# A change to a kernel

A Trainium2 kernel in raw Bass. Each change is traced through the code before it is run; then its result is given, and at the end why.

## The inputs

From the reference program:

~~~python
kernel_name = 'mk_flamingo_gated_d1_seqx_r4_b26ce0'
~~~

The reference program's inputs, by name, type and shape:

~~~text
x: float32 [32, 256, 256]
ctx_512: float32 [32, 77, 128]
g_xattn: float32 [1]
g_ffn: float32 [1]
L0_xattn_Wq: float32 [256, 256]
L0_xattn_bq: float32 [256]
L0_xattn_Wk: float32 [128, 256]
L0_xattn_bk: float32 [256]
L0_xattn_Wv: float32 [128, 256]
L0_xattn_bv: float32 [256]
L0_xattn_Wo: float32 [256, 256]
L0_xattn_bo: float32 [256]
L0_ffn_router: float32 [256, 8]
L0_ffn_experts_gate: float32 [8, 256, 128]
L0_ffn_experts_up: float32 [8, 256, 128]
L0_ffn_experts_down: float32 [8, 128, 256]
L0_ffn_shared_gate: float32 [256, 256]
L0_ffn_shared_up: float32 [256, 256]
L0_ffn_shared_down: float32 [256, 256]
~~~

## The kernel

This version passes the check below. Parts that the changes do not touch are left out, as marked.

~~~python
from contextlib import ExitStack
import concourse.bass as bass
from concourse import mybir
F32 = mybir.dt.float32
F32R = mybir.dt.float32r
U32 = mybir.dt.uint32
ALU = mybir.AluOpType
ACT = mybir.ActivationFunctionType
AX = mybir.AxisListType
P = 128
B, S, D = 32, 256, 256
LK, DC = 77, 128
HEADS, DK = 16, 16
NG, HPG = 4, 4
GW = HPG * LK
LE = LK + LK % 2
NB = -(-GW // P)
REST = GW - (NB - 1) * P
TPB = S // P
KD = D // P
E, DE, DS = 8, 128, 256
NCH = DS // P + E
NSH = DS // P
FW = NCH * P
PAIR = 2 * S
TPP = PAIR // P
NPAIR = B * S // PAIR
EPS = 1e-5
PEEL = 5
N_SMALL = 10
SCALE = DK ** -0.5
class Step:
    def __init__(self, k, off):
        self.k, self.off = k, off
    @property
    def index(self):
        return self.k * 2 + self.off
    @property
    def parity(self):
        return self.off % 2
    def plus(self, n):
        return Step(self.k, self.off + n)
    def count(self, per, n):
        return self.k * (2 * per) + (per * self.off + n)
def reach(eng, sem, step, per, n):
    if isinstance(step.k, int):
        if step.count(per, n) > 0:
            eng.wait_ge(sem, step.count(per, n))
    else:
        assert per * step.off + n > 0, "a register may hold zero"
        eng.wait_ge(sem, step.count(per, n))
def landed(eng, sems, step, n=1):
    value = step.k * (16 * n) + (step.off // 2 + 1) * (16 * n)
    if isinstance(step.k, int):
        if value > 0:
            eng.wait_ge(sems[step.parity], value)
    else:
        assert step.off // 2 + 1 > 0, "a register may hold zero"
        eng.wait_ge(sems[step.parity], value)
def f32(ap):
    return ap.bitcast(F32)
def build(nc, x, ctx_in, g_xattn, g_ffn, Wq, bq, Wk, bk, Wv, bv, Wo, bo, router,
          e_gate, e_up, e_down, s_gate, s_up, s_down, ident_in, mask_in, iota_in, out):
    with ExitStack() as ctx:
        def sb(name, shape, dt=F32):
            return ctx.enter_context(nc.sbuf_tensor(name, shape, dt))
        def sem(name):
            return ctx.enter_context(nc.semaphore(name))
# ... lines 69 to 97 left out
        xT = sb("xT", [P, 2, KD, S], F32R)
        cT = sb("cT", [P, 2, 2, NB * P], F32R)
        qf = sb("qf", [P, KD, S])
        qst = sb("qst", [P, NG, S], F32R)
        kt = sb("kt", [P, NG, LK])
        kt2 = sb("kt2", [P, 2, NG, LK], F32R)
        kbd = sb("kbd", [P, 2, NG, LK, HPG], F32R)
        vm = sb("vm", [P, NB * NG, HPG, DK])
        vbd = sb("vbd", [P, NB * NG, 2, HPG * DK], F32R)
        pr = sb("pr", [P, 2, TPB, NG, GW])
        mx = sb("mx", [P, 2, HEADS // 2])
        den = sb("den", [P, TPB, HEADS])
        rden = sb("rden", [P, TPB, HEADS])
        pT = sb("pT", [P, 2, NB * NG, S], F32R)
        otmp = sb("otmp", [64, KD, 2 * S])
        of = sb("of", [P, KD, S])
# ... lines 114 to 117 left out
        def over_pr(*dims):
            n = 1
            for d in dims:
                n *= d
            taken[0] += n
            flat = pr[:].rearrange("p a t g n -> p (a t g n)")[:, taken[0] - n:taken[0]]
            names = "abc"[:len(dims)]
            return flat.rearrange(f"p ({' '.join(names)}) -> p {' '.join(names)}", **dict(zip(names, dims))) \
                if len(dims) > 1 else flat
        x1p = over_pr(2, TPP, D)
        xh2 = over_pr(TPP, D)
# ... lines 129 to 131 left out
        top = over_pr(TPP, 8)
        topi = over_pr(TPP, 8).bitcast(U32)
        topf = over_pr(TPP, 8)
        ex = over_pr(TPP, E)
        hot = over_pr(2, TPP, E)
        esum = over_pr(TPP)
        einv = over_pr(TPP)
        coef = over_pr(2, TPP, E)
        h2 = pT[:].rearrange("p a b c -> p (a b c)")[:, 0:4 * PAIR].rearrange("p (a b c) -> p a b c", a=2, b=2)
        psS = ctx.enter_context(nc.psum_tensor("psS", [P, 4, 512], F32))
        psT = ctx.enter_context(nc.psum_tensor("psT", [P, 2, 512], F32))
        psM = ctx.enter_context(nc.psum_tensor("psM", [P, 2, 512], F32))
        x1_dram = nc.dram_tensor("x1_scratch", (B * S, D), F32, kind="Internal").ap()
        (w_in, w_hi, w_lo, w_zero, w_gain, w_bias, w_bvwo) = map(sem, (
            "w_in", "w_hi", "w_lo", "w_zero", "w_gain", "w_bias", "w_bvwo"))
        w_stage = [sem("w_stage0"), sem("w_stage1")]
        a_x = [sem("a_in0"), sem("a_in1")]
        a_res = [sem("a_res0"), sem("a_res1")]
        a_st = [sem("a_st0"), sem("a_st1")]
        (a_stat, a_mv, a_eps, a_rstd, a_xh, a_xTp, a_xThi, a_xTlo, a_cTp, a_cThi, a_cTlo, a_q, a_qf, a_qhi,
         a_qlo, a_k, a_kt, a_kthi, a_ktlo, a_kbhi, a_kblo, a_s, a_mx, a_sub, a_exp, a_den, a_rden, a_pn,
         a_pTp, a_pThi, a_pTlo, a_o, a_otmp, a_of, a_ohi, a_olo, a_v, a_vm, a_vhi, a_vlo, a_wo,
         a_xb, a_x1) = [sem("a_" + n) for n in (
            "stat mv eps rstd xh xTp xThi xTlo cTp cThi cTlo q qf qhi qlo k kt kthi ktlo kbhi kblo s mx "
            "sub exp den rden pn pTp pThi pTlo o otmp of ohi olo v vm vhi vlo wo xb x1").split()]
# ... lines 157 to 165 left out
        rows = lambda w: w.rearrange("(k p) n -> p k n", p=P)
        one = lambda t, i: t[:, i].rearrange("p a b -> p (a b)") if len(t.shape) == 4 else t[:, i]
        jobs = [([(rows(Wq), 0, (KD, D))], lambda i: one(wq, i), KD * D),
                ([(Wk.rearrange("p (g n) -> p g n", g=NG), 64 * r, (NG, P, 64)) for r in range(2)],
                 lambda i: one(wk, i), NG * P),
                ([(Wv, 0, None)], lambda i: wv[:, i], D),
                ([(rows(Wo), 0, (KD, D))], lambda i: one(wo, i), KD * D),
                ([(rows(router), 0, (KD, E))], lambda i: wr[:, i, :, 0:E], KD * E)]
        for w_s, w_e, target in ((s_gate, e_gate, wg), (s_up, e_up, wu)):
            for k in range(KD):
                jobs.append(([(w_s[k * P:(k + 1) * P, :], 0, None),
                              (w_e[:, k * P:(k + 1) * P, :].rearrange("e p d -> p e d"), DS, (E, DE))],
                             lambda i, k=k, target=target: target[:, i, k, :], FW))
        for h in range(2):
            n0, n1 = (0, 5) if h == 0 else (5, NCH)
            parts = ([(rows(s_down), 0, (NSH, D))] if h == 0 else [])
            m0 = NSH if h == 0 else n0
            parts.append((e_down[m0 - NSH:n1 - NSH].rearrange("e p d -> p e d"), (m0 - n0) * D, (n1 - m0, D)))
            jobs.append((parts, lambda i, n0=n0, n1=n1: wd[:, i, n0:n1, :].rearrange("p a b -> p (a b)"),
                         (n1 - n0) * D))
        def staged(n):
            parts, target, width = jobs[n]
            v = stage[n % 2][:, 0:width]
            return v.rearrange("p (a b) -> p a b", a=KD) if n == 4 else v
        job_parts = [sum(len(j[0]) for j in jobs[n % 2:n + 1:2]) for n in range(len(jobs))]
        @block.sync
        def _(sp):
            def load_x(b):
                reach(sp, a_xh, b, 1, -1)
                reach(sp, a_cTp, b, 1, -1)
                sp.dma_start(xin[:, b.parity], x[b.index].rearrange("(t p) d -> p t d", p=P)
                             ).then_inc(a_x[b.parity], 16)
                sp.dma_start(cin[:, b.parity], ctx_in[b.index]).then_inc(a_x[b.parity], 16)
            def load_res(b):
                reach(sp, a_xb, b, 1, -1)
                sp.dma_start(xres[:, b.parity], x[b.index].rearrange("(t p) d -> p t d", p=P)
                             ).then_inc(a_res[b.parity], 16)
            def store_x1(b):
                reach(sp, a_x1, b, 1, 1)
                sp.dma_start(x1_dram[bass.ds(b.index * S, S), :].rearrange("(t p) d -> p t d", p=P),
                             x1b[:, b.parity]).then_inc(a_st[b.parity], 16)
            def load_x1(p):
                landed(sp, b_st, p.plus(-2))
                sp.dma_start(x1p[:, p.parity],
                             x1_dram[bass.ds(p.index * PAIR, PAIR), :].rearrange("(t p) d -> p t d", p=P)
                             ).then_inc(b_x[p.parity], 16)
            def store_out(p):
                reach(sp, b_acc, p, NCH - NSH + 1, NCH - NSH + 1)
                sp.dma_start(out[bass.ds(p.index * PAIR, PAIR), :].rearrange("(t p) d -> p t d", p=P),
                             x1p[:, p.parity]).then_inc(b_st[p.parity], 16)
# ... lines 216 to 226 left out
            for n, (parts, target, width) in enumerate(jobs):
                if n >= 2:
                    sp.wait_ge(w_lo, n - 1)
                for src, at, dims in parts:
# ... lines 231 to 233 left out
                    elif len(dims) == 2:
                        dst = dst[:, at:at + dims[0] * dims[1]].rearrange("p (a b) -> p a b", a=dims[0])
                    else:
                        dst = dst[:, 0:dims[0] * dims[1]].rearrange("p (a b) -> p a b", a=dims[0])[
                            :, :, at:at + dims[2]]
                    sp.dma_start(dst, src).then_inc(w_stage[n % 2], 16)
            load_x(Step(0, 1))
            def iteration(i):
                last = isinstance(i.k, int)
                if not last or i.off + 2 < B:
                    load_x(i.plus(2))
                if not last or 1 <= i.off <= B:
                    load_res(i.plus(-1))
                if not last or i.off >= 2:
                    store_x1(i.plus(-2))
            for i in range(PEEL):
# ... lines 250 to 260 left out
            with sp.Fori(0, (NPAIR - 2) // 2) as k:
                for off in (1, 2):
                    load_x1(Step(k, off + 1))
                    store_out(Step(k, off))
            store_out(Step(0, NPAIR - 1))
            landed(sp, b_st, Step(0, NPAIR - 2))
            landed(sp, b_st, Step(0, NPAIR - 1))
        @block.tensor
        def _(pe):
            mm = nc.tensor.matmul
            def scores(i, steps):
                for s in steps:
                    t, hh = s // 2, s % 2
                    if s == 0:
                        reach(pe, a_qhi, i, 1, 1)
                        reach(pe, a_qlo, i, 2, 2)
                        reach(pe, a_kbhi, i, 1, 1)
                        reach(pe, a_kblo, i, 1, 1)
                    reach(pe, a_sub, i, 4, s - 1)
                    for g2 in range(2):
                        g = 2 * hh + g2
                        for part in range(2):
                            last = mm(psS[:, 2 * (s % 2) + g2, 0:GW], qst[:, g, t * P:(t + 1) * P],
                                      kbd[:, part, g].rearrange("p k j -> p (k j)"),
                                      start=(part == 0), stop=(part == 1))
                    last.then_inc(a_s, 1)
            def out_proj(i):
                reach(pe, a_ohi, i, 1, 1)
                reach(pe, a_olo, i, 1, 1)
                reach(pe, a_pTlo, i, 6, 6)
                for t in range(TPB):
                    n = 0
                    for m in range(KD):
                        for a, w in ((0, 0), (0, 1), (1, 0)):
                            last = mm(psT[:, 1, t * D:(t + 1) * D], oT[:, a, m, t * P:(t + 1) * P],
                                      wo[:, w, m, :], start=(n == 0), stop=(n == 5))
                            n += 1
                last.then_inc(a_wo, 1)
            def turn_x(b):
                reach(pe, a_xh, b, 1, 1)
                reach(pe, a_otmp, b, 1, -2)
                reach(pe, a_of, b, 1, -2)
                for k in range(KD):
                    for t in range(TPB):
                        last = nc.tensor.transpose(psM[:, 0, k * S + t * P:k * S + (t + 1) * P],
                                                   xh[:, t, k * P:(k + 1) * P], ident[:])
                last.then_inc(a_xTp, 1)
                landed(pe, a_x, b, 2)
                nc.tensor.transpose(psM[:, 1, 0:LK], cin[:, b.parity], ident[0:LK, 0:LK]).then_inc(a_cTp, 1)
            def queries(b):
                reach(pe, a_xThi, b, 1, 1)
                reach(pe, a_xTlo, b, 1, 1)
                for m in range(KD):
                    n = 0
                    for k in range(KD):
                        for w, a in ((0, 0), (1, 0), (0, 1)):
                            last = mm(psM[:, 0, m * S:(m + 1) * S], wq[:, w, k, m * P:(m + 1) * P],
                                      xT[:, a, k, :], start=(n == 0), stop=(n == 5))
                            n += 1
                last.then_inc(a_q, 1)
            def keys(b):
                reach(pe, a_cThi, b, 1, 1)
                reach(pe, a_cTlo, b, 1, 1)
                for g in range(NG):
                    for n, (w, a) in enumerate(((0, 0), (1, 0), (0, 1))):
                        last = mm(psM[:, 1, g * LE:(g + 1) * LE], wk[:, w, g, :], cT[:, b.parity, a, 0:LE * HPG:HPG],
                                  start=(n == 0), stop=(n == 2))
                last.then_inc(a_k, 1)
            def values(b):
                reach(pe, a_cThi, b, 1, 1)
                reach(pe, a_cTlo, b, 1, 1)
                reach(pe, a_pTlo, b.plus(-1), 6, 6)
                for blk in range(NB):
                    for n, (a, w) in enumerate(((0, 0), (0, 1), (1, 0))):
                        last = mm(psT[:, blk // 2, (blk % 2) * D:(blk % 2 + 1) * D],
                                  cT[:, b.parity, a, blk * P:(blk + 1) * P], wv[:, w, :], start=(n == 0), stop=(n == 2))
                last.then_inc(a_v, 1)
            def turn_p(b, steps):
                for s in steps:
                    t, blk = s // NB, s % NB
                    rows_of = P if blk < NB - 1 else REST
                    if blk == 0:
                        reach(pe, a_pn, b, 2, t + 1)
                    if s == 0:
                        reach(pe, a_vm, b, 1, 1)
                    if s == 1:
                        reach(pe, a_x1, b, 1, 0)
                    if s >= 2 and blk < NB - 1:
                        reach(pe, a_pTlo, b, 6, s - 1)
                    for g in range(NG):
                        if blk == NB - 2 and g == NG - 1:
                            reach(pe, a_pTlo, b, 6, s)
                        last = nc.tensor.transpose(psT[0:rows_of, s % 2, g * P:(g + 1) * P],
                                                   pr[:, b.parity, t, g, blk * P:blk * P + rows_of], ident[:])
                    last.then_inc(a_pTp, 1)
            def attend(b):
                reach(pe, a_pThi, b, 6, 6)
                reach(pe, a_pTlo, b, 6, 6)
                reach(pe, a_vhi, b, 1, 1)
                reach(pe, a_vlo, b, 1, 1)
                for g in range(NG):
                    n = 0
                    for blk in range(NB):
                        for part in range(2):
                            last = mm(psM[:, g // 2, (g % 2) * S:(g % 2 + 1) * S],
                                      vbd[:, blk * NG + g].rearrange("p a b -> p (a b)"),
                                      pT[:, part, blk * NG + g, :], start=(n == 0), stop=(n == 2 * NB - 1))
                            n += 1
                last.then_inc(a_o, 1)
            def iteration(i):
                inner = not isinstance(i.k, int)
                now, nxt = inner or i.off < B, inner or i.off + 1 < B
                past, out_of = inner or 1 <= i.off <= B, inner or i.off >= 2
                if now:
                    scores(i, (0, 1))
                if nxt:
                    turn_x(i.plus(1))
                if out_of:
                    out_proj(i.plus(-2))
                if past:
                    turn_p(i.plus(-1), (0, 1))
                if now:
                    scores(i, (2,))
                if nxt:
                    queries(i.plus(1))
                if past:
                    turn_p(i.plus(-1), (2,))
                if now:
                    scores(i, (3,))
                if nxt:
                    keys(i.plus(1))
                if past:
                    turn_p(i.plus(-1), (3, 4, 5))
                    read = i.plus(1) if nxt else Step(0, B - 1)
                    reach(pe, a_qf, read, 1, 1)
                    reach(pe, a_kt, read, 1, 1)
                    attend(i.plus(-1))
                if now:
                    values(i)
            pe.wait_ge(w_lo, 2)
            pe.wait_ge(w_hi, 2)
            pe.wait_ge(w_in, 16 * N_SMALL)
            pe.wait_ge(w_lo, len(jobs))
            pe.wait_ge(w_bias, 2)
            n = 0
            for m in range(KD):
                for a, w in ((0, 0), (0, 1), (1, 0)):
                    last = mm(psT[:, 0, 0:D], bv_b[:, a, m, :], wo[:, w, m, :], start=(n == 0), stop=(n == 5))
                    n += 1
            last.then_inc(w_bvwo, 1)
# ... lines 411 to 420 left out
            def transposes(p):
                reach(pe, b_xh, p, 1, 1)
                reach(pe, b_lg, p, 1, 0)
                for k in range(KD):
                    for t in range(TPP):
                        last = nc.tensor.transpose(psM[:, k, t * P:(t + 1) * P],
                                                   xh2[:, t, k * P:(k + 1) * P], ident[:])
                    last.then_inc(b_xTp, 1)
            def route(p):
                reach(pe, b_xThi, p, 2, 2)
                reach(pe, b_xTlo, p, 2, 2)
                n = 0
                for k in range(KD):
                    for w, a in ((0, 0), (1, 0), (0, 1)):
                        last = mm(psM[:, 0, :], wr[:, w, k, :], x2T[:, p.parity, a, k, :],
                                  start=(n == 0), stop=(n == 5))
                        n += 1
                last.then_inc(b_lgp, 1)
            def route_back(p):
                if isinstance(p.k, int):
                    reach(pe, b_lgT, p, 1, 1)
                for t in range(TPP):
                    last = nc.tensor.transpose(psM[:, 1, t * E:(t + 1) * E], lgT[:, t * P:(t + 1) * P],
                                               ident[0:E, 0:E])
                last.then_inc(b_lgt, 1)
            def gate_up(p, m):
                c = m % 2
                reach(pe, b_h, p, NCH, m - 1)
                for w2, base, done in ((wg, 0, b_g), (wu, 1, b_u)):
                    n = 0
                    for k in range(KD):
                        for w, a in ((0, 0), (1, 0), (0, 1)):
                            last = mm(psS[:, 2 * c + base, :], w2[:, w, k, m * P:(m + 1) * P],
                                      x2T[:, p.parity, a, k, :], start=(n == 0), stop=(n == 5))
                            n += 1
                    last.then_inc(done, 1)
            def down(p, m, ahead=False):
# ... lines 458 to 474 left out
                last.then_inc(b_y, 1)
            def pair(p, prep, nxt):
                for m in range(NCH):
                    if m + 1 < NCH:
# ... lines 479 to 498 left out
        def _(act):
# ... lines 500 to 506 left out
            def front_x(b):
                reach(act, a_xTp, b, 1, 1)
                reach(act, a_q, b, 1, 0)
                nc.scalar.copy(xT[:, 0].rearrange("p a b -> p (a b)"), psM[:, 0, :]).then_inc(a_xThi, 1)
                reach(act, a_cTp, b, 1, 1)
                reach(act, a_v, b, 1, -1)
                nc.scalar.copy(cT[:, b.parity, 0, 0:GW].rearrange("p (k j) -> p k j", j=HPG),
                               psM[:, 1, 0:LK].unsqueeze(2).broadcast_to([P, LK, HPG])).then_inc(a_cThi, 1)
            def front_q(b):
                reach(act, a_q, b, 1, 1)
                reach(act, a_qlo, b, 2, 0)
                for m in range(KD):
                    last = nc.scalar.activation(qf[:, m, :], psM[:, 0, m * S:(m + 1) * S], ACT.Identity,
                                                bias=bq_c[:, m:m + 1])
                last.then_inc(a_qf, 1)
            def front_qhi(b):
                reach(act, a_s, b, 4, 0)
                reach(act, a_qf, b, 1, 1)
                for r in range(2):
                    rs = slice(64 * r, 64 * r + 64)
                    last = nc.scalar.copy(qst[rs, r::2, :], qf[rs, :, :])
                last.then_inc(a_qhi, 1)
            def front_k(b):
                reach(act, a_kt, b, 1, 1)
                reach(act, a_kbhi, b, 1, 0)
                nc.scalar.copy(kt2[:, 0], kt[:]).then_inc(a_kthi, 1)
            def front_kb(b):
                reach(act, a_ktlo, b, 1, 1)
                reach(act, a_s, b, 4, 0)
                for j in range(HPG):
                    last = nc.scalar.activation(kbd[:, 1, :, :, j], f32(kt2[:, 1]), ACT.Copy,
                                                scale=mask[:, 0, j:j + 1])
                last.then_inc(a_kblo, 1)
            def exps(i, s):
                t, hh = s // 2, s % 2
                reach(act, a_sub, i, 4, s + 1)
                v = pr[:, i.parity, t, 2 * hh:2 * hh + 2, :]
                nc.scalar.activation(v, v, ACT.Exp, scale=SCALE).then_inc(a_exp, 1)
            def turned(b, steps):
                for s in steps:
                    t, blk = s // NB, s % NB
                    rs = slice(0, P if blk < NB - 1 else REST)
                    reach(act, a_pTp, b, 6, s + 1)
                    if s == 0:
                        reach(act, a_o, b, 1, 0)
                    nc.scalar.copy(pT[rs, 0, NG * blk:NG * (blk + 1), t * P:(t + 1) * P],
                                   psT[rs, s % 2, :].rearrange("p (g n) -> p g n", g=NG)).then_inc(a_pThi, 1)
            def attended(b):
                reach(act, a_o, b, 1, 1)
                reach(act, a_of, b, 1, 0)
                nc.scalar.copy(otmp[:], psM[64:P, :, :]).then_inc(a_otmp, 1)
            def attend_hi(b):
                reach(act, a_of, b, 1, 1)
                reach(act, a_wo, b, 1, 0)
                nc.scalar.copy(oT[:, 0], of[:]).then_inc(a_ohi, 1)
            def values(b):
                reach(act, a_vm, b, 1, 1)
                reach(act, a_o, b, 1, 0)
                nc.scalar.copy(vbd[:, :, 0, :], vm[:].rearrange("p a j d -> p a (j d)")).then_inc(a_vhi, 1)
            def iteration(i):
                inner = not isinstance(i.k, int)
                now, nxt, past = inner or i.off < B, inner or i.off + 1 < B, inner or 1 <= i.off <= B
                if now:
                    exps(i, 0)
                    exps(i, 1)
                if nxt:
                    front_x(i.plus(1))
                if past:
                    turned(i.plus(-1), (0, 1))
                if now:
                    exps(i, 2)
                if nxt:
                    front_q(i.plus(1))
                if past:
                    turned(i.plus(-1), (2,))
                if now:
                    exps(i, 3)
                if nxt:
                    front_k(i.plus(1))
                if past:
                    turned(i.plus(-1), (3,))
                if nxt:
                    front_qhi(i.plus(1))
                    front_kb(i.plus(1))
                if past:
                    turned(i.plus(-1), (4, 5))
                    attended(i.plus(-1))
                if now:
                    values(i)
                if past:
                    attend_hi(i.plus(-1))
            act.wait_ge(w_zero, 5)
            front_x(Step(0, 0))
            front_q(Step(0, 0))
            front_k(Step(0, 0))
            front_qhi(Step(0, 0))
            front_kb(Step(0, 0))
            for i in range(PEEL):
                iteration(Step(0, i))
            with act.Fori(0, (B - 3 - PEEL) // 2) as k:
                iteration(Step(k, PEEL))
                iteration(Step(k, PEEL + 1))
            for i in range(B - 3, B + 2):
                iteration(Step(0, i))
            def hi(p):
                for k in range(KD):
                    reach(act, b_xTp, p, 2, k + 1)
                    nc.scalar.copy(x2T[:, p.parity, 0, k, :], psM[:, k, :]).then_inc(b_xThi, 1)
            def logits(p):
                reach(act, b_lgp, p, 1, 1)
                reach(act, b_lgt, p, 1, 0)
                nc.scalar.copy(lgT[:], psM[0:E, 0, :]).then_inc(b_lgT, 1)
            def exp(p):
                reach(act, b_sub, p, 1, 1)
                nc.scalar.activation(ex[:], ex[:], ACT.Exp).then_inc(b_exp, 1)
            def chunk(p, m):
                reach(act, b_g, p, NCH, m + 1)
                reach(act, b_h, p, NCH, m - 1)
                nc.scalar.activation(sil[m % 2], psS[:, 2 * (m % 2), :], ACT.Silu).then_inc(b_sil, 1)
                reach(act, b_h, p, NCH, m + 1)
                reach(act, b_y, p, NCH, m - 1)
                nc.scalar.copy(h2[:, m % 2, 0, :], hf[:, m % 2, :]).then_inc(b_hhi, 1)
            def pair(p, prep):
                for m in range(NCH):
                    chunk(p, m)
                    if prep and m == 4:
                        hi(p.plus(1))
                    if prep and m == 5:
                        logits(p.plus(1))
                    if prep and m == 7:
                        exp(p.plus(1))
            hi(Step(0, 0))
# ... lines 639 to 646 left out
        def _(dve):
            V = nc.vector
# ... lines 649 to 658 left out
            def stats_of(b, src, done):
                for t in range(TPB):
                    V.bn_stats(stats[:, t, :], src[:, t, :]).then_inc(a_stat, 1)
                reach(dve, a_stat, b, TPB, TPB)
                V.memset(gate[:, 0:1], 0.0)
                for t in range(TPB):
                    last = V.bn_aggr(mv[:, t, :], stats[:, t, :])
                last.then_inc(done, 1)
            def norm_stats(b):
                landed(dve, a_x, b, 2)
                stats_of(b, xin[:, b.parity], a_mv)
            def norm(b):
                reach(dve, a_rstd, b, 1, 1)
                reach(dve, a_mv, b, 1, 1)
                reach(dve, a_xTp, b, 1, 0)
                for t in range(TPB):
                    last = V.tensor_scalar(xh[:, t, :], xin[:, b.parity, t, :], mv[:, t, 0:1], rstd[:, t:t + 1],
                                           ALU.subtract, ALU.mult)
                last.then_inc(a_xh, 1)
            def split_weights():
                for n, (parts, target, width) in enumerate(jobs):
                    dve.wait_ge(w_hi, n + 1)
                    V.tensor_tensor(target(1), staged(n), f32(target(0)), ALU.subtract
                                    ).then_inc(w_lo, 1)
                dve.wait_ge(w_lo, len(jobs))
            def shift(i, s):
                t, hh = s // 2, s % 2
                reach(dve, a_s, i, 4, s + 1)
                bank = psS[:, 2 * (s % 2):2 * (s % 2) + 2, 0:GW]
                reach(dve, a_sub, i, 4, s - 1)
                V.tensor_reduce(mx[:, s % 2, :], bank.rearrange("p g (k j) -> p g j k", j=HPG), AX.X, ALU.max
                                ).then_inc(a_mx, 1)
                reach(dve, a_mx, i, 4, s + 1)
                if s == 0:
                    reach(dve, a_pTp, i, 6, -6)
                V.tensor_tensor(
                    pr[:, i.parity, t, 2 * hh:2 * hh + 2, :].rearrange("p g (k j) -> p g k j", j=HPG),
                    bank.rearrange("p g (k j) -> p g k j", j=HPG),
                    mx[:, s % 2, :].rearrange("p (g j) -> p g j", g=2).unsqueeze(2).broadcast_to([P, 2, LK, HPG]),
                    ALU.subtract).then_inc(a_sub, 1)
            def sums(i, t):
                reach(dve, a_exp, i, 4, 2 * t + 2)
                reach(dve, a_rden, i, 2, t - 1)
                V.tensor_reduce(den[:, t, :], pr[:, i.parity, t].rearrange("p g (k j) -> p g j k", j=HPG),
                                AX.X, ALU.add).then_inc(a_den, 1)
                reach(dve, a_den, i, 2, t + 1)
                reach(dve, a_pn, i, 2, t - 1)
                V.reciprocal(rden[:, t, :], den[:, t, :]).then_inc(a_rden, 1)
            def residual(i):
                reach(dve, a_wo, i, 1, 1)
                reach(dve, a_xb, i, 1, 1)
                landed(dve, a_st, i.plus(-2))
                V.scalar_tensor_tensor(x1b[:, i.parity].rearrange("p a b -> p (a b)"), psT[:, 1, :],
                                       gains[:, 2:3], xbias[:].rearrange("p a b -> p (a b)"),
                                       ALU.mult, ALU.add).then_inc(a_x1, 1)
            def front(b):
                reach(dve, a_xThi, b, 1, 1)
                V.tensor_tensor(xT[:, 1].rearrange("p a b -> p (a b)"), psM[:, 0, :],
                                f32(xT[:, 0]).rearrange("p a b -> p (a b)"), ALU.subtract).then_inc(a_xTlo, 1)
                reach(dve, a_cThi, b, 1, 1)
                V.tensor_tensor(cT[:, b.parity, 1, 0:GW].rearrange("p (k j) -> p k j", j=HPG),
                                psM[:, 1, 0:LK].unsqueeze(2).broadcast_to([P, LK, HPG]),
                                f32(cT[:, b.parity, 0, 0:GW]).rearrange("p (k j) -> p k j", j=HPG), ALU.subtract
                                ).then_inc(a_cTlo, 1)
            def front_k(b):
                reach(dve, a_k, b, 1, 1)
                reach(dve, a_kthi, b, 1, 0)
                reach(dve, a_ktlo, b, 1, 0)
                V.tensor_tensor(kt[:], psM[:, 1, 0:NG * LE].rearrange("p (g k) -> p g k", g=NG)[:, :, 0:LK],
                                bk_c[:].unsqueeze(2).broadcast_to([P, NG, LK]), ALU.add).then_inc(a_kt, 1)
                reach(dve, a_kthi, b, 1, 1)
                reach(dve, a_kt, b, 1, 1)
                reach(dve, a_kblo, b, 1, 0)
                V.tensor_tensor(kt2[:, 1], kt[:], f32(kt2[:, 0]), ALU.subtract).then_inc(a_ktlo, 1)
            def turned(b, steps):
                for s in steps:
                    t, blk = s // NB, s % NB
                    rs = slice(0, P if blk < NB - 1 else REST)
                    reach(dve, a_pThi, b, 6, s + 1)
                    V.tensor_tensor(pT[rs, 1, NG * blk:NG * (blk + 1), t * P:(t + 1) * P],
                                    psT[rs, s % 2, :].rearrange("p (g n) -> p g n", g=NG),
                                    f32(pT[rs, 0, NG * blk:NG * (blk + 1), t * P:(t + 1) * P]), ALU.subtract
                                    ).then_inc(a_pTlo, 1)
            def attended(b):
                reach(dve, a_otmp, b, 1, 1)
                reach(dve, a_ohi, b, 1, 0)
                reach(dve, a_olo, b, 1, 0)
                for r in range(2):
                    last = V.tensor_tensor(of[64 * r:64 * r + 64, :, :], psM[0:64, :, r * S:(r + 1) * S],
                                           otmp[:, :, r * S:(r + 1) * S], ALU.add)
                last.then_inc(a_of, 1)
            def values(b):
                reach(dve, a_v, b, 1, 1)
                reach(dve, a_vlo, b, 1, 0)
                V.tensor_tensor(vm[:], psT[:].rearrange("p a b -> p (a b)")[:, 0:NB * D].rearrange(
                                    "p (a j d) -> p a j d", j=HPG, d=DK),
                                mask[:, 1].unsqueeze(1).unsqueeze(3).broadcast_to([P, NB * NG, HPG, DK]), ALU.mult
                                ).then_inc(a_vm, 1)
            def iteration(i):
                inner = not isinstance(i.k, int)
                now, nxt = inner or i.off < B, inner or i.off + 1 < B
                past, out_of = inner or 1 <= i.off <= B, inner or i.off >= 2
                after = inner or i.off + 2 < B
                if now:
                    shift(i, 0)
                    shift(i, 1)
                if nxt:
                    front(i.plus(1))
                if out_of:
                    residual(i.plus(-2))
                if past:
                    turned(i.plus(-1), (0,))
                if now:
                    shift(i, 2)
                if past:
                    turned(i.plus(-1), (1,))
                if now:
                    shift(i, 3)
                if past:
                    turned(i.plus(-1), (2,))
                if nxt:
                    front_k(i.plus(1))
                if past:
                    turned(i.plus(-1), (3,))
                if now:
                    sums(i, 0)
                if past:
                    turned(i.plus(-1), (4,))
                if now:
                    sums(i, 1)
                if past:
                    turned(i.plus(-1), (5,))
                if after:
                    norm_stats(i.plus(2))
                if past:
                    attended(i.plus(-1))
                if after:
                    norm(i.plus(2))
                if now:
                    values(i)
            norm_stats(Step(0, 0))
            norm(Step(0, 0))
            split_weights()
            dve.wait_ge(w_zero, 5)
            dve.wait_ge(w_gain, 1)
            dve.wait_ge(w_bvwo, 1)
            V.tensor_tensor(bo_g[:], psT[:, 0, 0:D], bo_g[:], ALU.add).then_inc(w_bias, 1)
            dve.wait_ge(w_bias, 3)
            V.tensor_scalar(bo_g[:], bo_g[:], gains[:, 2:3], None, ALU.mult).then_inc(w_bias, 1)
            front(Step(0, 0))
            norm_stats(Step(0, 1))
            front_k(Step(0, 0))
            norm(Step(0, 1))
# ... lines 812 to 818 left out
            def stats2(p):
                landed(dve, b_x, p)
                for t in range(TPP):
                    V.bn_stats(stats[:, t, :], x1p[:, p.parity, t, :]).then_inc(b_stat, 1)
                reach(dve, b_stat, p, TPP, TPP)
                V.memset(gate[:, 1:2], 0.0)
                for t in range(TPP):
                    last = V.bn_aggr(mv[:, t, :], stats[:, t, :])
                last.then_inc(b_mv, 1)
            def norm2(p):
                reach(dve, b_rstd, p, 1, 1)
                reach(dve, b_mv, p, 1, 1)
                reach(dve, b_xTp, p, 2, 0)
                for t in range(TPP):
                    last = V.tensor_scalar(xh2[:, t, :], x1p[:, p.parity, t, :], mv[:, t, 0:1], rstd[:, t:t + 1],
                                           ALU.subtract, ALU.mult)
                last.then_inc(b_xh, 1)
            def lo(p):
                for k in range(KD):
                    reach(dve, b_xThi, p, 2, k + 1)
                    V.tensor_tensor(x2T[:, p.parity, 1, k, :], psM[:, k, :], f32(x2T[:, p.parity, 0, k, :]),
                                    ALU.subtract).then_inc(b_xTlo, 1)
            def top2(p):
                reach(dve, b_lgt, p, 1, 1)
                V.tensor_copy(lg[:], psM[:, 1, 0:TPP * E].rearrange("p (t e) -> p t e", t=TPP)).then_inc(b_lg, 1)
                reach(dve, b_lg, p, 1, 1)
                V.memset(gate[:, 2:3], 0.0)
# ... lines 846 to 862 left out
            def coefs(p):
# ... lines 864 to 875 left out
                reach(dve, b_cf, p, 2, 1)
                V.tensor_scalar(coef[:, p.parity], ex[:], gains[:, 3:4], None, ALU.mult).then_inc(b_cf, 1)
            def hidden(p, m):
                c = m % 2
                reach(dve, b_sil, p, NCH, m + 1)
                reach(dve, b_u, p, NCH, m + 1)
                reach(dve, b_hlo, p, NCH, m - 1)
                V.tensor_tensor(hf[:, c, :], psS[:, 2 * c + 1, :], sil[c], ALU.mult).then_inc(b_h, 1)
                reach(dve, b_hhi, p, NCH, m + 1)
                V.tensor_tensor(h2[:, c, 1, :], hf[:, c, :], f32(h2[:, c, 0, :]), ALU.subtract
                                ).then_inc(b_hlo, 1)
            def add_up(p, m):
# ... lines 888 to 901 left out
                last.then_inc(b_acc, 1)
            def pair(p, prep, nxt):
                for m in range(NCH):
                    if m + 1 < NCH:
                        hidden(p, m + 1)
                    elif nxt:
                        hidden(p.plus(1), 0)
                    add_up(p, m)
                    if prep and m == 1:
                        stats2(p.plus(1))
                    if prep and m == 2:
                        norm2(p.plus(1))
                    if prep and m == 3:
                        lo(p.plus(1))
                    if prep and m == 5:
                        top2(p.plus(1))
                    if prep and m == 7:
                        coefs(p.plus(1))
            stats2(Step(0, 0))
# ... lines 921 to 931 left out
        def _(pool):
            G = nc.gpsimd
            def inv_std(step, n, mv_done, eps_done, rstd_done):
                reach(pool, mv_done, step, 1, 1)
                G.tensor_tensor(rstd[:, 0:n], mv[:, 0:n, 1], eps[:, 0:n], ALU.add).then_inc(eps_done, 1)
                reach(pool, eps_done, step, 1, 1)
                G.tensor_tensor(rstd[:, 0:n], rstd[:, 0:n], half_neg[:, 0:n], ALU.pow).then_inc(rstd_done, 1)
            def normalise(i, t):
                reach(pool, a_rden, i, 2, t + 1)
                for g2 in range(0, NG, 2):
                    v = pr[:, i.parity, t, g2:g2 + 2].rearrange("p g (k j) -> p g k j", j=HPG)
                    last = G.tensor_tensor(v, v, rden[:, t, HPG * g2:HPG * (g2 + 2)].rearrange("p (g j) -> p g j", g=2
                                           ).unsqueeze(2).broadcast_to([P, 2, LK, HPG]), ALU.mult)
                last.then_inc(a_pn, 1)
            def bias(b):
                landed(pool, a_res, b)
                reach(pool, a_x1, b, 1, 0)
                G.tensor_tensor(xbias[:], xres[:, b.parity], bo_g[:].unsqueeze(1).broadcast_to([P, TPB, D]),
                                ALU.add).then_inc(a_xb, 1)
            def front(b):
                reach(pool, a_qhi, b, 1, 1)
                reach(pool, a_s, b, 4, 0)
                reach(pool, a_pn, b, 2, -1)
                for r in range(2):
                    rs, ro = slice(64 * r, 64 * r + 64), slice(64 * (1 - r), 64 * (1 - r) + 64)
                    G.tensor_tensor(qst[ro, r::2, :], qf[rs, :, :], f32(qst[rs, r::2, :]), ALU.subtract
                                    ).then_inc(a_qlo, 1)
                    reach(pool, a_qlo, b, 2, r + 1)
                reach(pool, a_kthi, b, 1, 1)
                G.tensor_tensor(kbd[:, 0].rearrange("p g k j -> p (g k) j"),
                                f32(kt2[:, 0]).rearrange("p g k -> p (g k)").unsqueeze(2).broadcast_to([P, NG * LK, HPG]),
                                mask[:, 0].unsqueeze(1).broadcast_to([P, NG * LK, HPG]), ALU.mult
                                ).then_inc(a_kbhi, 1)
            def attend(b):
                reach(pool, a_ohi, b, 1, 1)
                G.tensor_tensor(oT[:, 1], of[:], f32(oT[:, 0]), ALU.subtract).then_inc(a_olo, 1)
            def values(b):
                reach(pool, a_vhi, b, 1, 1)
                G.tensor_tensor(vbd[:, :, 1, :], vm[:].rearrange("p a j d -> p a (j d)"), f32(vbd[:, :, 0, :]),
                                ALU.subtract).then_inc(a_vlo, 1)
            def iteration(i):
                inner = not isinstance(i.k, int)
                now, nxt = inner or i.off < B, inner or i.off + 1 < B
                past, out_of = inner or 1 <= i.off <= B, inner or i.off >= 2
                if out_of:
                    bias(i.plus(-2))
                if now:
                    normalise(i, 0)
                if nxt:
                    front(i.plus(1))
                if inner or i.off + 2 < B:
                    inv_std(i.plus(2), TPB, a_mv, a_eps, a_rstd)
                if now:
                    normalise(i, 1)
                if past:
                    attend(i.plus(-1))
                if now:
                    values(i)
            pool.wait_ge(w_zero, 3)
            inv_std(Step(0, 0), TPB, a_mv, a_eps, a_rstd)
            front(Step(0, 0))
            inv_std(Step(0, 1), TPB, a_mv, a_eps, a_rstd)
            pool.wait_ge(w_bias, 4)
            for i in range(PEEL):
                iteration(Step(0, i))
            with pool.Fori(0, (B - 3 - PEEL) // 2) as k:
                iteration(Step(k, PEEL))
                iteration(Step(k, PEEL + 1))
            for i in range(B - 3, B + 2):
                iteration(Step(0, i))
            inv_std(Step(0, 0), TPP, b_mv, b_eps, b_rstd)
            inv_std(Step(0, 1), TPP, b_mv, b_eps, b_rstd)
            with pool.Fori(0, (NPAIR - 2) // 2) as k:
                inv_std(Step(k, 2), TPP, b_mv, b_eps, b_rstd)
                inv_std(Step(k, 3), TPP, b_mv, b_eps, b_rstd)
_INS = ['x', 'ctx_512', 'g_xattn', 'g_ffn', 'L0_xattn_Wq', 'L0_xattn_bq', 'L0_xattn_Wk', 'L0_xattn_bk',
# ... lines 1008 to 1010 left out
def kernel(**inputs):
# ... lines 1012 to 1016 left out
    arrays["ident"] = np.eye(P, dtype=np.float32)
    row = np.arange(P)[:, None]
    arrays["head_masks"] = np.stack([row % (HPG * DK) // DK == np.arange(HPG), row % HPG == np.arange(HPG)],
                                    1).astype(np.float32)
    arrays["expert_numbers"] = np.tile(np.arange(E, dtype=np.float32), (P, 1))
    args = [nc.dram_tensor("in_" + n, a.shape, mybir.dt.from_np(a.dtype), kind="ExternalInput").ap()
            for n, a in arrays.items()]
    out = nc.dram_tensor("out", (B * S, D), F32, kind="ExternalOutput").ap()
# ... lines 1025 to 1028 left out
~~~

## The check

Each version is built for the chip and then run in the instruction-level simulator with its race detector on. The run must end, and the outputs must be finite and agree with the reference within bounds. A version can fail by a data race, a semaphore race, a deadlock, NaN or inf, wrong values, a read of memory that it has not written, or a refusal by the build. The simulator fills memory that was never written with NaN and refuses most reads of bytes that still belong to an earlier tile.

## Change 1, to the kernel above

~~~diff
--- before.py
+++ after.py
@@ -141,6 +141,7 @@
         psS = ctx.enter_context(nc.psum_tensor("psS", [P, 4, 512], F32))
         psT = ctx.enter_context(nc.psum_tensor("psT", [P, 2, 512], F32))
         psM = ctx.enter_context(nc.psum_tensor("psM", [P, 2, 512], F32))
+        turn_bank = [psT[:, 0], psT[:, 1], psT[:, 0], psM[:, 0], psM[:, 1], psT[:, 1]]
         x1_dram = nc.dram_tensor("x1_scratch", (B * S, D), F32, kind="Internal").ap()
         (w_in, w_hi, w_lo, w_zero, w_gain, w_bias, w_bvwo) = map(sem, (
             "w_in", "w_hi", "w_lo", "w_zero", "w_gain", "w_bias", "w_bvwo"))
@@ -287,7 +288,7 @@
             def out_proj(i):
                 reach(pe, a_ohi, i, 1, 1)
                 reach(pe, a_olo, i, 1, 1)
-                reach(pe, a_pTlo, i, 6, 6)
+                reach(pe, a_pTlo, i.plus(1), 6, 2)
                 for t in range(TPB):
                     n = 0
                     for m in range(KD):
@@ -335,22 +336,25 @@
                         last = mm(psT[:, blk // 2, (blk % 2) * D:(blk % 2 + 1) * D],
                                   cT[:, b.parity, a, blk * P:(blk + 1) * P], wv[:, w, :], start=(n == 0), stop=(n == 2))
                 last.then_inc(a_v, 1)
-            def turn_p(b, steps):
+            def turn_p(b, steps, read=None):
                 for s in steps:
                     t, blk = s // NB, s % NB
                     rows_of = P if blk < NB - 1 else REST
                     if blk == 0:
                         reach(pe, a_pn, b, 2, t + 1)
-                    if s == 0:
+                    if s < 2:
                         reach(pe, a_vm, b, 1, 1)
-                    if s == 1:
-                        reach(pe, a_x1, b, 1, 0)
-                    if s >= 2 and blk < NB - 1:
-                        reach(pe, a_pTlo, b, 6, s - 1)
+                    if s == 3:
+                        reach(pe, a_qf, read, 1, 1)
+                    if s == 4:
+                        reach(pe, a_kt, read, 1, 1)
                     for g in range(NG):
                         if blk == NB - 2 and g == NG - 1:
-                            reach(pe, a_pTlo, b, 6, s)
-                        last = nc.tensor.transpose(psT[0:rows_of, s % 2, g * P:(g + 1) * P],
+                            if s == 1:
+                                reach(pe, a_pTlo, b, 6, 1)
+                            else:
+                                reach(pe, a_x1, b, 1, 0)
+                        last = nc.tensor.transpose(turn_bank[s][0:rows_of, g * P:(g + 1) * P],
                                                    pr[:, b.parity, t, g, blk * P:blk * P + rows_of], ident[:])
                     last.then_inc(a_pTp, 1)
             def attend(b):
@@ -375,8 +379,6 @@
                     scores(i, (0, 1))
                 if nxt:
                     turn_x(i.plus(1))
-                if out_of:
-                    out_proj(i.plus(-2))
                 if past:
                     turn_p(i.plus(-1), (0, 1))
                 if now:
@@ -387,13 +389,12 @@
                     turn_p(i.plus(-1), (2,))
                 if now:
                     scores(i, (3,))
+                if out_of:
+                    out_proj(i.plus(-2))
                 if nxt:
                     keys(i.plus(1))
                 if past:
-                    turn_p(i.plus(-1), (3, 4, 5))
-                    read = i.plus(1) if nxt else Step(0, B - 1)
-                    reach(pe, a_qf, read, 1, 1)
-                    reach(pe, a_kt, read, 1, 1)
+                    turn_p(i.plus(-1), (3, 4, 5), i.plus(1) if nxt else Step(0, B - 1))
                     attend(i.plus(-1))
                 if now:
                     values(i)
@@ -550,7 +551,7 @@
                     if s == 0:
                         reach(act, a_o, b, 1, 0)
                     nc.scalar.copy(pT[rs, 0, NG * blk:NG * (blk + 1), t * P:(t + 1) * P],
-                                   psT[rs, s % 2, :].rearrange("p (g n) -> p g n", g=NG)).then_inc(a_pThi, 1)
+                                   turn_bank[s][rs].rearrange("p (g n) -> p g n", g=NG)).then_inc(a_pThi, 1)
             def attended(b):
                 reach(act, a_o, b, 1, 1)
                 reach(act, a_of, b, 1, 0)
@@ -565,10 +566,15 @@
                 nc.scalar.copy(vbd[:, :, 0, :], vm[:].rearrange("p a j d -> p a (j d)")).then_inc(a_vhi, 1)
             def iteration(i):
                 inner = not isinstance(i.k, int)
-                now, nxt, past = inner or i.off < B, inner or i.off + 1 < B, inner or 1 <= i.off <= B
+                now, nxt = inner or i.off < B, inner or i.off + 1 < B
+                past, out_of = inner or 1 <= i.off <= B, inner or i.off >= 2
                 if now:
                     exps(i, 0)
                     exps(i, 1)
+                if out_of:
+                    attend_hi(i.plus(-2))
+                if past:
+                    values(i.plus(-1))
                 if nxt:
                     front_x(i.plus(1))
                 if past:
@@ -582,19 +588,14 @@
                 if now:
                     exps(i, 3)
                 if nxt:
+                    front_qhi(i.plus(1))
                     front_k(i.plus(1))
                 if past:
-                    turned(i.plus(-1), (3,))
+                    turned(i.plus(-1), (3, 4, 5))
                 if nxt:
-                    front_qhi(i.plus(1))
                     front_kb(i.plus(1))
                 if past:
-                    turned(i.plus(-1), (4, 5))
                     attended(i.plus(-1))
-                if now:
-                    values(i)
-                if past:
-                    attend_hi(i.plus(-1))
             act.wait_ge(w_zero, 5)
             front_x(Step(0, 0))
             front_q(Step(0, 0))
@@ -736,7 +737,7 @@
                     rs = slice(0, P if blk < NB - 1 else REST)
                     reach(dve, a_pThi, b, 6, s + 1)
                     V.tensor_tensor(pT[rs, 1, NG * blk:NG * (blk + 1), t * P:(t + 1) * P],
-                                    psT[rs, s % 2, :].rearrange("p (g n) -> p g n", g=NG),
+                                    turn_bank[s][rs].rearrange("p (g n) -> p g n", g=NG),
                                     f32(pT[rs, 0, NG * blk:NG * (blk + 1), t * P:(t + 1) * P]), ALU.subtract
                                     ).then_inc(a_pTlo, 1)
             def attended(b):
@@ -764,32 +765,25 @@
                     shift(i, 1)
                 if nxt:
                     front(i.plus(1))
+                if past:
+                    turned(i.plus(-1), (0, 1))
+                if now:
+                    shift(i, 2)
+                if past:
+                    turned(i.plus(-1), (2,))
+                if now:
+                    shift(i, 3)
+                if after:
+                    norm_stats(i.plus(2))
                 if out_of:
                     residual(i.plus(-2))
-                if past:
-                    turned(i.plus(-1), (0,))
-                if now:
-                    shift(i, 2)
-                if past:
-                    turned(i.plus(-1), (1,))
-                if now:
-                    shift(i, 3)
-                if past:
-                    turned(i.plus(-1), (2,))
                 if nxt:
                     front_k(i.plus(1))
                 if past:
-                    turned(i.plus(-1), (3,))
+                    turned(i.plus(-1), (3, 4, 5))
                 if now:
                     sums(i, 0)
-                if past:
-                    turned(i.plus(-1), (4,))
-                if now:
                     sums(i, 1)
-                if past:
-                    turned(i.plus(-1), (5,))
-                if after:
-                    norm_stats(i.plus(2))
                 if past:
                     attended(i.plus(-1))
                 if after:
@@ -951,7 +945,8 @@
             def front(b):
                 reach(pool, a_qhi, b, 1, 1)
                 reach(pool, a_s, b, 4, 0)
-                reach(pool, a_pn, b, 2, -1)
+                reach(pool, a_vlo, b, 1, -1)
+                reach(pool, a_pn, b, 2, -2)
                 for r in range(2):
                     rs, ro = slice(64 * r, 64 * r + 64), slice(64 * (1 - r), 64 * (1 - r) + 64)
                     G.tensor_tensor(qst[ro, r::2, :], qf[rs, :, :], f32(qst[rs, r::2, :]), ALU.subtract
@@ -974,19 +969,17 @@
                 now, nxt = inner or i.off < B, inner or i.off + 1 < B
                 past, out_of = inner or 1 <= i.off <= B, inner or i.off >= 2
                 if out_of:
+                    attend(i.plus(-2))
                     bias(i.plus(-2))
-                if now:
-                    normalise(i, 0)
+                if past:
+                    values(i.plus(-1))
                 if nxt:
                     front(i.plus(1))
                 if inner or i.off + 2 < B:
                     inv_std(i.plus(2), TPB, a_mv, a_eps, a_rstd)
                 if now:
+                    normalise(i, 0)
                     normalise(i, 1)
-                if past:
-                    attend(i.plus(-1))
-                if now:
-                    values(i)
             pool.wait_ge(w_zero, 3)
             inv_std(Step(0, 0), TPB, a_mv, a_eps, a_rstd)
             front(Step(0, 0))
~~~

### Trace

1. The hunks in order:
 - A `turn_bank` list: steps 0..5 of `turn_p` use psT0, psT1, psT0, psM0, psM1, psT1.
 - `out_proj`: its `a_pTlo` wait becomes `i.plus(1), 6, 2`; it writes psT1.
 - `turn_p`: new argument `read`; `a_vm` for s<2; `a_qf` at s=3 and `a_kt` at s=4; `a_pTlo` or `a_x1` before the last transpose of s=1 or s=4; target from `turn_bank`.
 - PE `iteration`: `out_proj` moves after `scores(i, (3,))`; `read` is passed in.
 - ACT `turned` reads `turn_bank`; `attend_hi` moves to batch i-2 early, `values` to i-1 early; `front_qhi` goes before `front_k`, `front_kb` after all turns.
 - DVE `turned` reads `turn_bank`; `norm_stats`, `residual`, `turned` and `sums` are reordered.
 - Pool `front`: `a_vlo` -1 and `a_pn` -2; `attend(i-2)` and `values(i-1)` move to the front, `normalise` to the end.

2. Constants: GW = 4*77 = 308, NB = 3, REST = 52, B = 32, PEEL = 5. `reach` waits for `per * index + n`. So blk = 1 holds for s=1 and s=4, and the blocks of REST rows are s=2 and s=5.

3. psT0 is written by s=0, s=2 and `values`. Can s=2 overwrite s=0 before it is read? The last transpose of s=1 waits `reach(pe, a_pTlo, b, 6, 1)`, which DVE gives after ACT's copy for s=0 (`a_pThi` 6b+1). PE matmuls keep program order, so s=2 is behind that wait. `values(i)` waits `a_pTlo, b.plus(-1), 6, 6`. The next s=0 waits `a_vm`.

4. psT1 in iteration i is written by s=1 of i-1, `out_proj(i-2)`, s=5 of i-1, then `values(i)`. `out_proj(i-2)` waits 6(i-1)+2, so both readers of s=1 are done. Does s=5 overwrite what `residual(i-2)` has yet to read? The last transpose of s=4 waits `reach(pe, a_x1, b, 1, 0)`, which is i-1, so residuals 0..i-2 are finished. `values(i)` waits for all six turns; s=1 of the next iteration waits `a_vm`, closing the bank's cycle.

5. psM0 and psM1: `queries(i+1)` leaves psM0 for `front_q`, and s=3 waits `a_qf`. `keys(i+1)` leaves psM1 for DVE `front_k`, and s=4 waits `a_kt`. `attend` waits for all six `a_pThi` and `a_pTlo`. At i=31 and 32 no `turn_x` runs: what orders s=3 behind `attended(i-2)`? `out_proj(i-2)` precedes it and waits `a_ohi`, which ACT raises after `reach(act, a_of, b, 1, 1)`; `a_of` in turn follows `a_otmp`. Both psM readers are therefore finished.

6. SBUF handoffs of the moved blocks. ACT `attend_hi(i-2)` waits `a_wo` i-2, so `oT` of batch i-3 has been consumed. DVE `attended(i-1)` waits `a_ohi` and `a_olo` for batch i-2 before rewriting `of`. ACT `values(i-1)` waits `a_vm` i and `a_o` i-1 before rewriting `vbd`. DVE `values(i)` waits `a_vlo` i, before which Pool read `vm` for batch i-1, itself after `a_vhi`. The new Pool waits at b=i+1 are `a_vlo` = i and `a_pn` = 2i, both raised earlier on that queue.

7. Does the reorder make a cycle in a middle iteration, say i=10?
 - DVE `residual(8)` waits `a_wo` 9 from `out_proj(8)`.
 - That needs `a_ohi` 9 (ACT `attend_hi(8)`, early in iteration 10), `a_olo` 9 (Pool `attend(8)`, first in iteration 10) and `a_pTlo` 6*9+2 = 56 (DVE `turned(9, (0, 1))`, before `residual`).
 - DVE `front_k(11)` follows with `keys(11)`, which PE issues after `out_proj(8)`. ACT `front_k(11)` precedes its turns 3..5, and DVE has `front_k` before those too.
 - Pool `normalise(10, 0)` waits `a_rden` from `sums(10)`, which needs turns of batch 9 only; those need `a_pn` up to 20, raised in Pool iteration 9.
 No cycle appears.

8. `norm_stats(i+2)` now runs earlier, rewriting `stats` and `mv`. `norm(i+1)` was queued on DVE in the preceding iteration and raised `a_xh` to i+2; PE `turn_x(i+1)` waits for that, ACT `front_x(i+1)` waits for its `a_xTp`, and DVE `front(i+1)`, which stands before `norm_stats(i+2)`, waits `a_xThi` i+2. Pool's read of `mv` for i+1 preceded `a_rstd`, for which `norm(i+1)` waited. The load waits `a_xh` i+1, so the xin slot of batch i is free.

9. Operands: `turn_bank[s][rs]` is at most [128, 512] F32, one 2 KiB bank, which the PSUM section of the Trainium skill gives as the limit of one matmul output. ACT and DVE may read PSUM, and no Pool operand is in it. Only one tensor input of each DVE `turned` is in PSUM. The element count is 4*128 as before.

10. Ends of the loops. First trips: `out_proj(0)` at i=2 waits 6*1+2 = 8, met by `turned(1, (0, 1))`. Last trips: at i=32, `out_proj(30)` waits 6*31+2 = 188, met by `turned(31, (0, 1))` under `past` (1 <= 32 <= 32).
 At i=33, `out_of` holds and PE calls `out_proj(Step(0, 31))`. The line `reach(pe, a_pTlo, i.plus(1), 6, 2)` has step 32, so 6*32+2 = 194 and `wait_ge(a_pTlo, 194)`. Who can raise it that far? The only increment is `.then_inc(a_pTlo, 1)` in DVE `turned`, called under `past` for batches 0..31: 32*6 = 192. There is no batch 32, and `past` is false at i=33. The value stops at 192.

11. Could iteration 33 be missing on PE, whose outer loop is among the left-out lines? Batch 31 reaches `out_proj` only at i=33, and the printed ACT and Pool loops are `range(B - 3, B + 2)`, ending at 33. Without it `a_wo` would stay at 31 and DVE `residual(31)`, which waits 32, would hang anyway. The old form, `reach(pe, a_pTlo, i, 6, 6)`, asked for 6*31+6 = 192 here, which is met. `reach` skips only counts that are not positive, so nothing drops the 194.

12. Consequence: PE stops before `out_proj(31)`, `a_wo` never reaches 32, `residual(31)` never raises `a_x1` to 32, and `store_x1(31)` on sync waits for it without end. The second phase on PE is never entered, so no output is stored. The bodies of `add_up`, `down`, `coefs` and `top2` are partly left out, but PE never gets there.

13. Weighing: the bank reuse in steps 3 to 5 and the buffers in steps 6 and 8 are ordered by printed waits, so no race is expected earlier. The wait for 194 against a total of 192 is unmeetable on every schedule. The forecast is a hang in the last iteration of the first phase.

Verdict before the run: it deadlocks (chance of passing: 2 in 100).

### Result

The version deadlocked.

~~~text
DeadlockException: Deadlock detected!
simulate(): machine quiescent with 53 timeline(s) still parked — deadlock:
  core 0 I-1818: parked on SemWait { wait: SyncWait { sync_type: semaphore, id: 145, ant_name: Some("a_pTlo"), wait_mode: sem_ge_imm, wait_value: Some(194), wait_reg: None }, receive_overhead_ns: 29 }
  core 0 I-1836: parked on DeviceA
~~~

## Trying a fix

Step 10 already found this: the parked `a_pTlo` wait for 194 is the one in `out_proj(Step(0, 31))`, where turns stop at 192. The final batch needs 192, while every earlier batch must keep the wait covering the next batch's first two turns.

~~~diff
--- before.py
+++ after.py
@@ -289,5 +289,6 @@
                 reach(pe, a_ohi, i, 1, 1)
                 reach(pe, a_olo, i, 1, 1)
-                reach(pe, a_pTlo, i.plus(1), 6, 2)
+                final = isinstance(i.k, int) and i.off == B - 1
+                reach(pe, a_pTlo, i, 6, 6 if final else 8)
                 for t in range(TPB):
                     n = 0
~~~

Count 8 on batch `i` equals the changed line's count, so batches 0 to 30 keep their guard on psT1. Batch 31 asks for 6*31+6 = 192, which DVE reaches after reading s=5, the last turn in that bank. No later turn exists there. The remaining risk is a second fault in the drain or the second phase, whose opening waits are partly left out; the printed handoffs of the reordered blocks hold, so that risk is small. Chance of passing: 92 in 100.

The patched version passed the check.

The pass confirms that the simulated run now ends with outputs within bounds; it was not run on a chip. The patch cures the fault. At the end it adds no order beyond need, since s=5 of batch 31 was read from psT1, the bank that `out_proj(31)` rewrites. No part of the change is given up. PE `iteration`, which calls `out_proj`, could pass the count instead.

## Why change 1 failed

The rule that decides the case follows from `reach` and `wait_ge`: a semaphore wait above the total of its increments cannot end. Before the change, `out_proj` counted the turns of its own batch, which always exist. A chip would hang too, as the debugging page of the Trainium skill lists unsatisfiable waits among the causes of hangs (not run).

The trace in hindsight. The forecast of the trace was right, and step 10 decided it. Step 11 rested on the left-out PE loop, inferred from the ACT and Pool loops; the parked wait settles that iteration 33 is there. Step 7 found no cycle in the middle iterations; the pass of the patched version agrees with that. It also supports the bank handoffs of steps 3 to 5 in the simulator.

To carry over. When a wait in a pipelined kernel is moved from one batch's count to the next batch's, compute it for the last batch and compare it with the total that the increments ever reach.
